# A change to a kernel

A Trainium2 kernel in Tile. Each change is traced through the code before it is run; then its result is given, and at the end why.

## The inputs

From the reference program:

~~~python
kernel_name = 'mk_seq_postln_d1_jaxref_r4_21fde0'
_drawn_inputs = setup_inputs
def setup_inputs(seed: int=0):
    np.random.seed(seed)
    _w = jnp.asarray
    def _L0_attn_setup():
        import jax, jax.numpy as jnp
        import numpy as np
        D_MODEL = 512
        NUM_HEADS = 16
        HEAD_DIM = D_MODEL // NUM_HEADS
        def _rotary(x, head_dim):
            T = x.shape[-2]
            pos = jnp.arange(T, dtype=jnp.float32)[:, None]
            dim = jnp.arange(head_dim // 2, dtype=jnp.float32)[None, :]
            angle = pos * (1.0 / jnp.power(10000.0, 2.0 * dim / head_dim))
            cos = jnp.cos(angle)
            sin = jnp.sin(angle)
            x1 = x[..., :head_dim // 2]
            x2 = x[..., head_dim // 2:]
            return jnp.concatenate([x1 * cos - x2 * sin, x2 * cos + x1 * sin], axis=-1)
        key = jax.random.key(seed)
        ks = jax.random.split(key, 9)
        B, T, D, H, HD = (2, 512, D_MODEL, NUM_HEADS, HEAD_DIM)
        s = 1.0 / np.sqrt(D)
        return {'x': jax.random.normal(ks[0], (B, T, D), jnp.float32), 'Wq': jax.random.normal(ks[1], (D, D), jnp.float32) * s, 'bq': jnp.zeros((D,), jnp.float32), 'Wk': jax.random.normal(ks[2], (D, HD), jnp.float32) * s, 'bk': jnp.zeros((HD,), jnp.float32), 'Wv': jax.random.normal(ks[3], (D, HD), jnp.float32) * s, 'bv': jnp.zeros((HD,), jnp.float32), 'Wo': jax.random.normal(ks[4], (D, D), jnp.float32) * s, 'bo': jnp.zeros((D,), jnp.float32)}
    _L0_attn_in = _L0_attn_setup()
    def _L0_ffn_setup():
        import jax, jax.numpy as jnp
        import numpy as np
        EPS = 1e-08
        def _quantize(w):
            gamma = jnp.mean(jnp.abs(w))
            return jnp.clip(jnp.round(w / (gamma + EPS)), -1.0, 1.0)
        def _bitlinear(x, w):
            return jnp.matmul(x, _quantize(w).T)
        key = jax.random.key(seed)
        k1, k2, k3, k4 = jax.random.split(key, 4)
        d, h = (512, 1408)
        x = jax.random.normal(k1, (4, 512, d), dtype=jnp.float32)
        w1 = jax.random.normal(k2, (h, d), dtype=jnp.float32)
        w2 = jax.random.normal(k3, (h, d), dtype=jnp.float32)
        w3 = jax.random.normal(k4, (d, h), dtype=jnp.float32)
        return {'x': x, 'w1': w1, 'w2': w2, 'w3': w3}
    _L0_ffn_in = _L0_ffn_setup()
    _d = {'L0_attn_x': _L0_attn_in['x'], 'L0_attn_Wq': _L0_attn_in['Wq'], 'L0_attn_bq': _L0_attn_in['bq'], 'L0_attn_Wk': _L0_attn_in['Wk'], 'L0_attn_bk': _L0_attn_in['bk'], 'L0_attn_Wv': _L0_attn_in['Wv'], 'L0_attn_bv': _L0_attn_in['bv'], 'L0_attn_Wo': _L0_attn_in['Wo'], 'L0_attn_bo': _L0_attn_in['bo'], 'L0_ffn_w1': _L0_ffn_in['w1'], 'L0_ffn_w2': _L0_ffn_in['w2'], 'L0_ffn_w3': _L0_ffn_in['w3']}
    _x0 = _d['L0_attn_x']
    _d['L0_attn_x'] = jax.random.normal(jax.random.fold_in(jax.random.key(seed), 1), (4, 512, 512), dtype=_x0.dtype)
    del _x0
    return _d
def setup_inputs(seed=0):
    import zlib
    import numpy as np
    out = dict(_drawn_inputs(seed))
    spreads = {'L0_attn_bq': (0.0, 0.553),
     'L0_attn_bk': (0.0, 0.764),
     'L0_attn_bv': (0.0, 0.1),
     'L0_attn_bo': (0.0, 0.1)}
    factors = {}
    for name, (base, spread) in spreads.items():
        noise = np.random.default_rng([zlib.crc32(name.encode()), seed]).standard_normal(out[name].shape)
        drawn = base * np.exp(spread * noise) if base else spread * noise
        out[name] = jnp.asarray(drawn.astype(out[name].dtype))
    for name, factor in factors.items():
        out[name] = (out[name] * factor).astype(out[name].dtype)
    return out
~~~

## The kernel

This version passes the check below.

~~~python
from contextlib import ExitStack
import concourse.bass as bass
import concourse.tile as tile
from concourse import mybir
from concourse.bass import ts
from concourse.masks import make_identity
from concourse._compat import with_exitstack
F32 = mybir.dt.float32
F32R = mybir.dt.float32r
BF16 = mybir.dt.bfloat16
AF = mybir.ActivationFunctionType
ALU = mybir.AluOpType
AX = mybir.AxisListType
PSUM = bass.MemoryType.PSUM
DRAM = bass.MemoryType.DRAM
P = 128
HD = 32
HALF = HD // 2
LN_EPS = 1e-5
Q_EPS = 1e-8
@with_exitstack
def postln_block(
    ctx: ExitStack,
    tc: tile.TileContext,
    x: bass.AP,
    xT: bass.AP,
    wq: bass.AP,
    bq: bass.AP,
    wkv: bass.AP,
    bkv: bass.AP,
    wo: bass.AP,
    bo: bass.AP,
    wf: bass.AP,
    cos: bass.AP,
    sin: bass.AP,
    out: bass.AP,
):
    nc = tc.nc
    B, T, D = x.shape
    NC = D // P
    NT = T // P
    NF = wf.shape[1]
    NG = P // HD
    SCALE = 1.0 / float(HD) ** 0.5
    W = 512
    const = ctx.enter_context(tc.tile_pool(name="const", bufs=1))
    small = ctx.enter_context(tc.tile_pool(name="small", bufs=2))
    work = ctx.enter_context(tc.tile_pool(name="work", bufs=2))
    xp = ctx.enter_context(tc.tile_pool(name="xp", bufs=8))
    hp = ctx.enter_context(tc.tile_pool(name="hp", bufs=12))
    wp = ctx.enter_context(tc.tile_pool(name="wp", bufs=4))
    esp = ctx.enter_context(tc.tile_pool(name="esp", bufs=6))
    dram = ctx.enter_context(tc.tile_pool(name="dram", bufs=1, space=DRAM))
    ps_sc = ctx.enter_context(tc.tile_pool(name="ps_sc", bufs=2, space=PSUM))
    ps_acc = ctx.enter_context(tc.tile_pool(name="ps_acc", bufs=1, space=PSUM))
    ps_mm = ctx.enter_context(tc.tile_pool(name="ps_mm", bufs=2, space=PSUM))
    pin = tc.keep_in_program_order
    def mm(out, lhsT, rhs, start, stop):
        tc.keep_in_program_order(nc.tensor.matmul(out, lhsT=lhsT, rhs=rhs, start=start, stop=stop))
    def transpose(out, in_, identity):
        tc.keep_in_program_order(nc.tensor.transpose(out, in_, identity))
    ident = const.tile([P, P], F32, name="ident")
    make_identity(nc, ident)
    ones = const.tile([P, P], F32, name="ones")
    nc.gpsimd.memset(ones, 1.0)
    ones_r = const.tile([P, P], F32R, name="ones_r")
    nc.gpsimd.memset(ones_r.bitcast(F32), 1.0)
    eps_t = const.tile([P, 1], F32, name="eps_t")
    nc.gpsimd.memset(eps_t, LN_EPS)
    wkv_sb = const.tile([P, NC, P], F32, name="wkv_sb")
    wq_sb = const.tile([P, NC, D], F32, name="wq_sb")
    wo_sb = const.tile([P, NC, D], F32, name="wo_sb")
    bq_sb = const.tile([P, NC], F32, name="bq_sb")
    bkv_sb = const.tile([P, 1], F32, name="bkv_sb")
    bo_sb = const.tile([P, D], F32, name="bo_sb")
    cos_sb = const.tile([P, T], F32, name="cos_sb")
    sin_sb = const.tile([P, T], F32, name="sin_sb")
    class Batch:
        pass
    batches = [Batch() for _ in range(B)]
    def load_xT(b):
        batches[b].xT = work.tile([P, NC, T], F32, tag="xT", name="xT", bufs=1)
        for c in range(NC):
            nc.sync.dma_start(out=batches[b].xT[:, c, :], in_=xT[b, :, c, :])
    nc.sync.dma_start(out=wkv_sb, in_=wkv.rearrange("(c p) m -> p c m", p=P))
    load_xT(0)
    nc.sync.dma_start(out=bkv_sb, in_=bkv)
    nc.sync.dma_start(out=bq_sb, in_=bq)
    nc.sync.dma_start(out=cos_sb, in_=cos)
    nc.sync.dma_start(out=sin_sb, in_=sin)
    for c in range(NC):
        nc.sync.dma_start(out=wq_sb[:, c, :], in_=wq[ts(c, P), :])
    kept = [[dram.tile([P, W], F32R, name=f"w{m}_{f}") for f in range(NF)] for m in range(3)]
    def quantized():
        jobs = [(m, last, f) for m in range(3) for last in (False, True) for f in range(NF)]
        raws, part, hi = {}, {}, {}
        def load(k):
            if k < len(jobs):
                m, _, f = jobs[k]
                raws[k] = wp.tile([P, W], F32, tag="wd", name="raw", bufs=6)
                nc.sync.dma_start(out=raws[k], in_=wf[m, f])
        AHEAD = 4
        for k in range(AHEAD):
            load(k)
        for k, (m, last, f) in enumerate(jobs):
            load(k + AHEAD)
            raw = raws.pop(k)
            if not last:
                if f == 0:
                    part[m] = small.tile([P, NF], F32, tag="part", name="part")
                junk = small.tile([P, W], BF16, tag="sgn", name="junk")
                pin(nc.scalar.activation(junk, raw, AF.Abs, accum_out=part[m][:, f : f + 1]))
                if f == NF - 1:
                    row = small.tile([P, 1], F32, tag="row", name="row")
                    nc.vector.tensor_reduce(row, part[m], AX.X, ALU.add)
                    pg = ps_mm.tile([P, 1], F32, tag="mm", name="pg")
                    mm(pg, ones, row, True, True)
                    gamma = small.tile([P, 1], F32, tag="gamma", name="gamma")
                    nc.vector.tensor_scalar(gamma, pg, 1.0 / (NF * W * P), Q_EPS, ALU.mult, ALU.add)
                    hi[m] = small.tile([P, 1], F32, tag="hi", name="hi")
                    nc.vector.tensor_scalar(hi[m], gamma, 0.5, None, ALU.mult)
            else:
                sgn = small.tile([P, W], BF16, tag="sgn", name="sgn")
                pin(nc.scalar.activation(sgn, raw, AF.Sign, bias=hi[m]))
                q = wp.tile([P, W], F32R, tag="wg", name="q")
                pin(nc.vector.scalar_tensor_tensor(q, raw, hi[m], sgn, ALU.is_gt, ALU.min))
                nc.sync.dma_start(out=kept[m][f].bitcast(F32), in_=q.bitcast(F32))
            yield
    swap = [(i + HALF) % HD for i in range(HD)]
    def rotated(outs, src, bias, r, n, pool):
        w = work.tile([P, T], F32, tag="rot_b", name="w")
        a = work.tile([P, T], F32, tag="rot_c", name="a", bufs=1)
        if pool:
            nc.gpsimd.tensor_tensor(a[0:n], r[0:n], cos_sb[0:n], ALU.mult)
        else:
            nc.vector.scalar_tensor_tensor(a[0:n], src[0:n], bias[0:n], cos_sb[0:n], ALU.add, ALU.mult)
        nc.vector.stream_shuffle(w[0:n], r[0:n], swap)
        nc.vector.tensor_tensor(w[0:n], w[0:n], sin_sb[0:n], ALU.mult)
        for out, rows in outs:
            nc.vector.tensor_tensor(out, a[rows], w[rows], ALU.add)
    def project_in(b):
        s = batches[b]
        n = P - HD
        pk = ps_mm.tile([P, T], F32, tag="mm", name="pk")
        for c in range(NC):
            mm(pk, wkv_sb[:, c, :], s.xT[:, c, :], c == 0, c == NC - 1)
            if c == 1:
                yield -1.8
        kv = work.tile([P, T], F32, tag="rot_a", name="kv")
        nc.scalar.activation(kv, pk, AF.Identity, bias=bkv_sb)
        s.kT = work.tile([P, T], F32, tag="kT", name="kT")
        rotated(
            [(s.kT[0:n], slice(0, n)), (s.kT[n:P], slice(0, HD))], pk, bkv_sb, kv, n, b == 0
        )
        yield 1.8
        s.qT = work.tile([P, NC, T], F32, tag="qT", name="qT")
        s.q_ready = 0
        for c in range(NC):
            pq = ps_mm.tile([P, T], F32, tag="mm", name="pq")
            for d in range(NC):
                mm(pq, wq_sb[:, d, ts(c, P)], s.xT[:, d, :], d == 0, d == NC - 1)
                if d == 1:
                    yield -1.8
            r = work.tile([P, T], F32, tag="rot_a", name="r")
            nc.scalar.activation(r, pq, AF.Identity, bias=bq_sb[:, c : c + 1])
            rotated(
                [(s.qT[:, c, :], slice(0, P))], pq, bq_sb[:, c : c + 1], r, P, b == 0
            )
            if c == 0:
                pv = ps_mm.tile([P, NT, HD], F32, tag="mm", name="pv")
                for t in range(NT):
                    transpose(pv[:, t, :], kv[n:P, ts(t, P)], ident[n:P, n:P])
                s.v = work.tile([P, NT, HD], F32, tag="v", name="v")
                nc.scalar.copy(s.v, pv)
            s.q_ready = c + 1
            yield 1.8
        if b + 1 < B:
            load_xT(b + 1)
    def maxima(b, c, t):
        s = batches[b]
        assert s.q_ready > c
        if t == 0:
            s.mx[c] = small.tile([P, NG, NT], F32, tag="mx", name="mx")
        for j in range(2):
            ps = ps_sc.tile([P, 2, T], F32, tag="sc", name="ps")
            for i in range(2):
                rows = ts(2 * j + i, HD)
                mm(ps[:, i, :], s.qT[rows, c, ts(t, P)], s.kT[rows, :], True, True)
            with tc.high_priority():
                nc.vector.tensor_reduce(s.mx[c][:, 2 * j : 2 * j + 2, t], ps, AX.X, ALU.max)
    def spread(b, c):
        s = batches[b]
        pm = ps_mm.tile([NG * NT, P], F32, tag="mm", name="pm")
        transpose(pm, s.mx[c].rearrange("p i t -> p (i t)"), ident)
        m = small.tile([NG * NT, 2, P], F32R, tag="m", name="m")
        mH, mL = m[:, 0, :], m[:, 1, :]
        nc.scalar.mul(mH, pm, -1.0)
        nc.vector.scalar_tensor_tensor(mL, pm, -1.0, mH.bitcast(F32), ALU.mult, ALU.subtract)
        s.negm[c] = work.tile([P, T], F32R, tag="negm", name="negm", bufs=3)
        rows = dram.tile([2, NG, T], F32, tag="rows", name="rows", bufs=3)
        nc.sync.dma_start(
            out=rows.rearrange("n i (t k) -> (i t) n k", k=P), in_=m.bitcast(F32)
        )
        for n in range(2):
            nc.sync.dma_start(
                out=s.negm[c].bitcast(F32).rearrange("(i r) k -> i r k", r=HD)[:, n],
                in_=rows[n],
            )
    def scores(b, c, t):
        s = batches[b]
        pss = []
        for j in range(2):
            ps = ps_sc.tile([P, 2, T], F32, tag="sc", name="ps")
            pss.append(ps)
            for i in range(2):
                rows = ts(2 * j + i, HD)
                mm(ps[:, i, :], s.kT[rows, ts(t, P)], s.qT[rows, c, :], True, False)
        for j, ps in enumerate(pss):
            for i in range(2):
                rows = slice(HD * (2 * j + i), HD * (2 * j + i) + 2)
                mm(ps[:, i, :], ones_r[rows, :], s.negm[c][rows, :], False, True)
        es = []
        for j, ps in enumerate(pss):
            e = esp.tile([P, 2, T], F32, tag="es", name="es")
            with tc.high_priority():
                nc.scalar.activation(e, ps, AF.Exp, scale=SCALE)
            es.append(e)
        if b > 0:
            if t == 0:
                s.first = es
            elif t == 1:
                s.total = [work.tile([P, 2, T], F32, tag=f"total{j}", name="total", bufs=1) for j in range(2)]
                for j in range(2):
                    nc.gpsimd.tensor_tensor(s.total[j], s.first[j], es[j], ALU.add)
            else:
                for j in range(2):
                    nc.gpsimd.tensor_tensor(s.total[j], s.total[j], es[j], ALU.add)
        return es
    def columns(out, left, right, start, stop):
        for i in range(NG):
            mm(out[ts(i, HD), :], left, right[i // 2][:, i % 2, :], start, stop)
    def weigh(b, c, t, es):
        s = batches[b]
        if t == 0:
            s.acc = ps_acc.tile([P, T], F32, tag="acc", name="acc")
            s.ctxT[c] = work.tile([P, T], F32, tag="ctxT", name="ctxT", bufs=6)
        columns(s.acc, s.v[:, t, :], es, t == 0, t == NT - 1)
        if b == 0:
            if t == 0:
                s.den = ps_acc.tile([P, T], F32, tag="den", name="den")
            columns(s.den, ones[:, 0:HD], es, t == 0, t == NT - 1)
        if t == NT - 1:
            nc.scalar.copy(s.ctxT[c], s.acc)
    def normalize(b, c):
        s = batches[b]
        if b > 0:
            s.den = ps_acc.tile([P, T], F32, tag="den", name="den")
            columns(s.den, ones[:, 0:HD], s.total, True, True)
        sums = work.tile([P, T], F32, tag="sums", name="sums", bufs=1)
        nc.scalar.copy(sums, s.den)
        flat = [dram.tile([NG, T], F32, tag=f"flat{i}", name="flat", bufs=3) for i in range(2)]
        nc.sync.dma_start(out=flat[0], in_=sums.rearrange("(i r) k -> i r k", r=HD)[:, 0])
        few = small.tile([P, NG * T // P], F32, tag="few", name="few")
        nc.sync.dma_start(out=few, in_=flat[0].rearrange("i (r j) -> (i r) j", r=HD))
        pin(nc.vector.reciprocal(few, few))
        nc.sync.dma_start(out=flat[1].rearrange("i (r j) -> (i r) j", r=HD), in_=few)
        rden = work.tile([P, T], F32, tag="rden", name="rden", bufs=1)
        for i in range(NG):
            nc.sync.dma_start(out=rden[ts(i, HD), :], in_=flat[1][i].partition_broadcast(HD))
        yield
        pin(nc.vector.tensor_tensor(s.ctxT[c], s.ctxT[c], rden, ALU.mult))
    def layernorm(hs, mv):
        rstd = small.tile([P, NT], F32, tag="rstd", name="rstd")
        nc.scalar.activation(rstd, mv[:, :, 1], AF.Sqrt, bias=eps_t)
        nc.vector.reciprocal(rstd, rstd)
        shift = small.tile([P, NT], F32, tag="shift", name="shift")
        nc.vector.scalar_tensor_tensor(shift, mv[:, :, 0], -1.0, rstd, ALU.mult, ALU.mult)
        for t, h in enumerate(hs):
            nc.scalar.activation(
                h, h, AF.Identity, bias=shift[:, t : t + 1], scale=rstd[:, t : t + 1]
            )
    def stats(h, mv, t):
        st = small.tile([P, 6], F32, tag="st", name="st", bufs=4)
        nc.vector.bn_stats(st, h)
        nc.vector.bn_aggr(mv[:, t, :], st)
    def load_x(b):
        batches[b].x = []
        for t in range(NT):
            xt = xp.tile([P, D], F32, tag="x", name="xt")
            nc.sync.dma_start(out=xt, in_=x[b, ts(t, P), :])
            nc.gpsimd.tensor_tensor(xt, xt, bo_sb, ALU.add)
            batches[b].x.append(xt)
    def project_out(b):
        s = batches[b]
        mv = small.tile([P, NT, 2], F32, tag="mv", name="mv")
        for t in range(NT):
            po = ps_mm.tile([P, D], F32, tag="mm", name="po")
            for c in range(NC):
                mm(po, s.ctxT[c][:, ts(t, P)], wo_sb[:, c, :], c == 0, c == NC - 1)
                if c == 1:
                    yield -1.8
            nc.vector.tensor_tensor(s.x[t], s.x[t], po, ALU.add)
            stats(s.x[t], mv, t)
            if t == NT - 1:
                layernorm(s.x, mv)
            yield 1.8
    def split(head, tail, whole):
        nc.scalar.copy(head, whole)
        nc.vector.tensor_tensor(tail, whole, head.bitcast(F32), ALU.subtract)
    def feed_forward(b):
        s = batches[b]
        y = [work.tile([P, NC, T], F32R, tag=f"y{i}", name=f"y{i}", bufs=1) for i in range(2)]
        for t in range(NT):
            pt = ps_mm.tile([P, NC, P], F32, tag="mm", name="pt")
            for c in range(NC):
                transpose(pt[:, c, :], s.x[t][:, ts(c, P)], ident)
            split(y[0][:, :, ts(t, P)], y[1][:, :, ts(t, P)], pt)
            yield 0.9
        mv = small.tile([P, NT, 2], F32, tag="mv2", name="mv2")
        half = (NF + 1) // 2
        for fs in (range(half), range(half, NF)):
            h = []
            for f in fs:
                ps = []
                for m in range(2):
                    w = wp.tile([P, NC, P], F32R, tag="wg", name="wg")
                    nc.sync.dma_start(
                        out=w.bitcast(F32).rearrange("p c m -> p (c m)"),
                        in_=kept[m][f].bitcast(F32),
                    )
                    g = ps_mm.tile([P, T], F32, tag="mm", name="gu")
                    for c in range(NC):
                        for i, part in enumerate(y):
                            mm(g, w[:, c, :], part[:, c, :], c == 0 and i == 0, c == NC - 1 and i == 1)
                    ps.append(g)
                    if m == 0:
                        th = work.tile([P, T], F32, tag="th", name="th")
                        nc.scalar.activation(th, g, AF.Tanh, scale=0.5)
                        yield 1.9
                hw = work.tile([P, T], F32, tag="hw", name="hw")
                nc.vector.scalar_tensor_tensor(hw, th, 1.0, ps[1], ALU.add, ALU.mult)
                parts = [hp.tile([P, T], F32R, tag="h", name=f"h{i}") for i in range(2)]
                split(*parts, hw)
                h.append(parts)
                yield 1.9
            w3 = []
            for f in fs:
                w = wp.tile([P, W], F32R, tag="wd", name="wd", bufs=6)
                nc.sync.dma_start(out=w.bitcast(F32), in_=kept[2][f].bitcast(F32))
                w3.append(w)
            for t in range(NT):
                po = ps_mm.tile([P, D], F32, tag="mm", name="po")
                for n, w in enumerate(w3):
                    for i in range(2):
                        mm(
                            po,
                            h[n][i][:, ts(t, P)],
                            w,
                            n == 0 and i == 0,
                            n == len(w3) - 1 and i == 1,
                        )
                nc.vector.scalar_tensor_tensor(s.x[t], po, 0.5, s.x[t], ALU.mult, ALU.add)
                if fs[0]:
                    stats(s.x[t], mv, t)
                    if t == NT - 1:
                        layernorm(s.x, mv)
                        for u in range(NT):
                            nc.sync.dma_start(out=out[b, ts(u, P), :], in_=s.x[u])
                yield 0.24 * 2 * len(w3)
    class Fill:
        def __init__(self):
            self.gens, self.first, self.due, self.open = [], [], 0.0, False
        def add(self, gen):
            self.gens.append(gen)
        def add_first(self, gen):
            self.first.append(gen)
        def one(self):
            if not self.open:
                self.gens, self.first = self.first + self.gens, []
            while self.gens:
                length = next(self.gens[0], None)
                if length is not None:
                    self.open = length < 0
                    return abs(length)
                self.gens.pop(0)
            return None
        def draw(self, us):
            self.due += us
            while self.due > 0.9:
                length = self.one()
                if length is None:
                    self.due = 0.0
                    break
                self.due -= length
    weights = quantized()
    def quantize(n=2):
        for _ in range(n):
            next(weights, None)
    for s in batches:
        s.negm, s.mx, s.ctxT = {}, {}, {}
    steps = [(b, c, t) for b in range(B) for c in range(NC) for t in range(NT)]
    LEAD = 6
    PER = NC * NT
    fill = Fill()
    fill.add(project_in(0))
    while not getattr(batches[0], "q_ready", 0):
        fill.one()
    nc.sync.dma_start(out=wo_sb, in_=wo.rearrange("(c p) m -> p c m", p=P))
    nc.sync.dma_start(out=bo_sb, in_=bo.partition_broadcast(P))
    fill.add(project_in(1))
    def find_maxima(n):
        if n >= len(steps):
            return
        b, c, t = steps[n]
        while batches[b].q_ready <= c:
            fill.one()
        maxima(*steps[n])
    for n in range(LEAD):
        find_maxima(n)
        quantize()
        fill.draw(1.8)
        if n == NT:
            spread(*steps[n - 1][:2])
    def feed(b):
        fill.add_first(project_out(b))
        fill.add(feed_forward(b))
    last = None
    late = []
    for n, (b, c, t) in enumerate(steps):
        if n % PER == 0:
            pace = 1.8 if b == 0 else (6.0 if b + 1 < B else 4.2)
        while late and n >= late[0][0]:
            late.pop(0)[1]()
        es = scores(b, c, t)
        if last is not None:
            weigh(*last)
        last = (b, c, t, es)
        if t == NT - 1:
            g = normalize(b, c)
            late.append((n + 2, lambda g=g: next(g)))
            late.append((n + 3, lambda g=g: next(g, None)))
            if c == NC - 1:
                late.append((n + 3, lambda b=b: feed(b)))
        if c == NC // 2 and t == 0:
            load_x(b)
        fill.draw(0.4 * pace)
        find_maxima(n + LEAD)
        quantize()
        fill.draw(0.6 * pace)
        m = n + LEAD
        if m % NT == 0 and m < len(steps) + 1:
            spread(*steps[m - 1][:2])
        if c == 0 and t == 0 and 0 < b < B - 1:
            fill.add_first(project_in(b + 1))
    weigh(*last)
    fill.draw(4.0)
    fill.draw(4.0)
    for when, do in late:
        fill.draw(4.0)
        do()
    while fill.one() is not None:
        pass
def kernel(
    L0_attn_x, L0_attn_Wq, L0_attn_bq, L0_attn_Wk, L0_attn_bk, L0_attn_Wv, L0_attn_bv,
    L0_attn_Wo, L0_attn_bo, L0_ffn_w1, L0_ffn_w2, L0_ffn_w3,
):
    import numpy as np
    import concourse.bacc as bacc
    from concourse.bass_utils import run_bass_kernel_spmd
    f32 = np.float32
    B, T, D = L0_attn_x.shape
    F = L0_ffn_w1.shape[0]
    NC, NF = D // P, F // P
    pos = np.arange(T, dtype=f32)[:, None]
    dim = np.arange(HALF, dtype=f32)[None, :]
    angle = pos * (f32(1.0) / np.power(f32(10000.0), f32(2.0) * dim / f32(HD)))
    c, s = np.cos(angle).T, np.sin(angle).T
    cos = np.tile(np.concatenate([c, c]), (P // HD, 1))
    sin = np.tile(np.concatenate([-s, s]), (P // HD, 1))
    def tiles(w):
        return np.asarray(w).reshape(NF, P, NC, P).transpose(0, 3, 2, 1).reshape(NF, P, D)
    wk, wv = np.asarray(L0_attn_Wk), np.asarray(L0_attn_Wv)
    bk, bv = np.asarray(L0_attn_bk), np.asarray(L0_attn_bv)
    ins = {
        "x": L0_attn_x,
        "xT": np.asarray(L0_attn_x).reshape(B, T, NC, P).transpose(0, 3, 2, 1),
        "wq": L0_attn_Wq,
        "bq": np.asarray(L0_attn_bq).reshape(-1, P).T,
        "wkv": np.concatenate([wk, wk, wk, wv], axis=1),
        "bkv": np.concatenate([bk, bk, bk, bv])[:, None],
        "wo": L0_attn_Wo,
        "bo": L0_attn_bo,
        "wf": np.stack(
            [tiles(L0_ffn_w1), tiles(L0_ffn_w2), np.asarray(L0_ffn_w3).T.reshape(NF, P, D)]
        ),
        "cos": cos,
        "sin": sin,
    }
    nc = bacc.Bacc("TRN2", target_bir_lowering=False, num_devices=1)
    arrays, args = {}, []
    for name, a in ins.items():
        a = np.ascontiguousarray(a)
        arrays[f"in_{name}"] = a
        args.append(
            nc.dram_tensor(f"in_{name}", a.shape, mybir.dt.from_np(a.dtype), kind="ExternalInput").ap()
        )
    args.append(nc.dram_tensor("out_0", L0_attn_x.shape, F32, kind="ExternalOutput").ap())
    with tile.TileContext(nc) as tc:
        postln_block(tc, *args)
    r = run_bass_kernel_spmd(nc, [arrays], core_ids=[0])
    return r.results[0]["out_0"]
~~~

## The check

Each version is built for the chip and then run in the instruction-level simulator with its race detector on. The run must end, and the outputs must be finite and agree with the reference within bounds. A version can fail by a data race, a semaphore race, a deadlock, NaN or inf, wrong values, a read of memory that it has not written, or a refusal by the build. The simulator fills memory that was never written with NaN and refuses most reads of bytes that still belong to an earlier tile. Tile gives a tile its slot at its first write; tiles of one tag take their slots in the order in which the code first writes them, while other ready work may be reordered; a deadlock over slots is found when the kernel is built. The race detector takes semaphore waits and drains, with what follows from them, as order. Queue order serves between TensorE's matmuls and transposes, except in the row-tile case below; on another engine it does not order a compute instruction's write after an earlier compute instruction's read, whatever the distance. It also counts as data races, when nothing orders them, two engines on one PSUM bank and 32-partition quadrant, reads included; two matmuls from different row tiles of one tiling mode into one bank and quadrant; and two Pool instructions in which different Q7 cores both read or both write the same 16 partitions, the cores being counted from each operand's start partition. A wait on an engine's compute instruction covers its earlier compute instructions. Most reads of SBUF or PSUM bytes last written under another tensor's name are refused, padding included.

## Change 1, to the kernel above

~~~diff
--- before.py
+++ after.py
@@ -47,7 +47,7 @@
     small = ctx.enter_context(tc.tile_pool(name="small", bufs=2))
     work = ctx.enter_context(tc.tile_pool(name="work", bufs=2))
     xp = ctx.enter_context(tc.tile_pool(name="xp", bufs=8))
-    hp = ctx.enter_context(tc.tile_pool(name="hp", bufs=12))
+    hp = ctx.enter_context(tc.tile_pool(name="hp", bufs=8))
     wp = ctx.enter_context(tc.tile_pool(name="wp", bufs=4))
     esp = ctx.enter_context(tc.tile_pool(name="esp", bufs=6))
     dram = ctx.enter_context(tc.tile_pool(name="dram", bufs=1, space=DRAM))
@@ -57,6 +57,8 @@
     pin = tc.keep_in_program_order
     def mm(out, lhsT, rhs, start, stop):
         tc.keep_in_program_order(nc.tensor.matmul(out, lhsT=lhsT, rhs=rhs, start=start, stop=stop))
+    def move(out, in_):
+        pin(nc.sync.dma_start(out=out, in_=in_))
     def transpose(out, in_, identity):
         tc.keep_in_program_order(nc.tensor.transpose(out, in_, identity))
     ident = const.tile([P, P], F32, name="ident")
@@ -81,15 +83,15 @@
     def load_xT(b):
         batches[b].xT = work.tile([P, NC, T], F32, tag="xT", name="xT", bufs=1)
         for c in range(NC):
-            nc.sync.dma_start(out=batches[b].xT[:, c, :], in_=xT[b, :, c, :])
-    nc.sync.dma_start(out=wkv_sb, in_=wkv.rearrange("(c p) m -> p c m", p=P))
+            move(batches[b].xT[:, c, :], xT[b, :, c, :])
+    move(wkv_sb, wkv.rearrange("(c p) m -> p c m", p=P))
     load_xT(0)
-    nc.sync.dma_start(out=bkv_sb, in_=bkv)
-    nc.sync.dma_start(out=bq_sb, in_=bq)
-    nc.sync.dma_start(out=cos_sb, in_=cos)
-    nc.sync.dma_start(out=sin_sb, in_=sin)
+    move(bkv_sb, bkv)
+    move(bq_sb, bq)
+    move(cos_sb, cos)
+    move(sin_sb, sin)
     for c in range(NC):
-        nc.sync.dma_start(out=wq_sb[:, c, :], in_=wq[ts(c, P), :])
+        move(wq_sb[:, c, :], wq[ts(c, P), :])
     kept = [[dram.tile([P, W], F32R, name=f"w{m}_{f}") for f in range(NF)] for m in range(3)]
     def quantized():
         jobs = [(m, last, f) for m in range(3) for last in (False, True) for f in range(NF)]
@@ -97,9 +99,9 @@
         def load(k):
             if k < len(jobs):
                 m, _, f = jobs[k]
-                raws[k] = wp.tile([P, W], F32, tag="wd", name="raw", bufs=6)
-                nc.sync.dma_start(out=raws[k], in_=wf[m, f])
-        AHEAD = 4
+                raws[k] = wp.tile([P, W], F32, tag="wd", name="raw", bufs=5)
+                nc.gpsimd.dma_start(out=raws[k], in_=wf[m, f])
+        AHEAD = 3
         for k in range(AHEAD):
             load(k)
         for k, (m, last, f) in enumerate(jobs):
@@ -124,7 +126,7 @@
                 pin(nc.scalar.activation(sgn, raw, AF.Sign, bias=hi[m]))
                 q = wp.tile([P, W], F32R, tag="wg", name="q")
                 pin(nc.vector.scalar_tensor_tensor(q, raw, hi[m], sgn, ALU.is_gt, ALU.min))
-                nc.sync.dma_start(out=kept[m][f].bitcast(F32), in_=q.bitcast(F32))
+                nc.gpsimd.dma_start(out=kept[m][f].bitcast(F32), in_=q.bitcast(F32))
             yield
     swap = [(i + HALF) % HD for i in range(HD)]
     def rotated(outs, src, bias, r, n, pool):
@@ -148,13 +150,12 @@
                 yield -1.8
         kv = work.tile([P, T], F32, tag="rot_a", name="kv")
         nc.scalar.activation(kv, pk, AF.Identity, bias=bkv_sb)
-        s.kT = work.tile([P, T], F32, tag="kT", name="kT")
+        s.kT = work.tile([P, T], F32, tag="kT", name="kT", bufs=3)
         rotated(
             [(s.kT[0:n], slice(0, n)), (s.kT[n:P], slice(0, HD))], pk, bkv_sb, kv, n, b == 0
         )
         yield 1.8
-        s.qT = work.tile([P, NC, T], F32, tag="qT", name="qT")
-        s.q_ready = 0
+        s.qT = []
         for c in range(NC):
             pq = ps_mm.tile([P, T], F32, tag="mm", name="pq")
             for d in range(NC):
@@ -163,29 +164,28 @@
                     yield -1.8
             r = work.tile([P, T], F32, tag="rot_a", name="r")
             nc.scalar.activation(r, pq, AF.Identity, bias=bq_sb[:, c : c + 1])
+            s.qT.append(work.tile([P, T], F32, tag="qT", name="qT", bufs=10))
             rotated(
-                [(s.qT[:, c, :], slice(0, P))], pq, bq_sb[:, c : c + 1], r, P, b == 0
+                [(s.qT[c], slice(0, P))], pq, bq_sb[:, c : c + 1], r, P, b == 0
             )
             if c == 0:
                 pv = ps_mm.tile([P, NT, HD], F32, tag="mm", name="pv")
                 for t in range(NT):
                     transpose(pv[:, t, :], kv[n:P, ts(t, P)], ident[n:P, n:P])
-                s.v = work.tile([P, NT, HD], F32, tag="v", name="v")
+                s.v = work.tile([P, NT, HD], F32, tag="v", name="v", bufs=3)
                 nc.scalar.copy(s.v, pv)
-            s.q_ready = c + 1
             yield 1.8
         if b + 1 < B:
             load_xT(b + 1)
     def maxima(b, c, t):
         s = batches[b]
-        assert s.q_ready > c
         if t == 0:
             s.mx[c] = small.tile([P, NG, NT], F32, tag="mx", name="mx")
         for j in range(2):
             ps = ps_sc.tile([P, 2, T], F32, tag="sc", name="ps")
             for i in range(2):
                 rows = ts(2 * j + i, HD)
-                mm(ps[:, i, :], s.qT[rows, c, ts(t, P)], s.kT[rows, :], True, True)
+                mm(ps[:, i, :], s.qT[c][rows, ts(t, P)], s.kT[rows, :], True, True)
             with tc.high_priority():
                 nc.vector.tensor_reduce(s.mx[c][:, 2 * j : 2 * j + 2, t], ps, AX.X, ALU.max)
     def spread(b, c):
@@ -197,15 +197,13 @@
         nc.scalar.mul(mH, pm, -1.0)
         nc.vector.scalar_tensor_tensor(mL, pm, -1.0, mH.bitcast(F32), ALU.mult, ALU.subtract)
         s.negm[c] = work.tile([P, T], F32R, tag="negm", name="negm", bufs=3)
+        yield
         rows = dram.tile([2, NG, T], F32, tag="rows", name="rows", bufs=3)
-        nc.sync.dma_start(
-            out=rows.rearrange("n i (t k) -> (i t) n k", k=P), in_=m.bitcast(F32)
-        )
+        move(rows.rearrange("n i (t k) -> (i t) n k", k=P), m.bitcast(F32))
+        yield
         for n in range(2):
-            nc.sync.dma_start(
-                out=s.negm[c].bitcast(F32).rearrange("(i r) k -> i r k", r=HD)[:, n],
-                in_=rows[n],
-            )
+            move(s.negm[c].bitcast(F32).rearrange("(i r) k -> i r k", r=HD)[:, n], rows[n])
+        yield
     def scores(b, c, t):
         s = batches[b]
         pss = []
@@ -214,7 +212,7 @@
             pss.append(ps)
             for i in range(2):
                 rows = ts(2 * j + i, HD)
-                mm(ps[:, i, :], s.kT[rows, ts(t, P)], s.qT[rows, c, :], True, False)
+                mm(ps[:, i, :], s.kT[rows, ts(t, P)], s.qT[c][rows, :], True, False)
         for j, ps in enumerate(pss):
             for i in range(2):
                 rows = slice(HD * (2 * j + i), HD * (2 * j + i) + 2)
@@ -258,17 +256,22 @@
             columns(s.den, ones[:, 0:HD], s.total, True, True)
         sums = work.tile([P, T], F32, tag="sums", name="sums", bufs=1)
         nc.scalar.copy(sums, s.den)
+        yield
         flat = [dram.tile([NG, T], F32, tag=f"flat{i}", name="flat", bufs=3) for i in range(2)]
-        nc.sync.dma_start(out=flat[0], in_=sums.rearrange("(i r) k -> i r k", r=HD)[:, 0])
+        move(flat[0], sums.rearrange("(i r) k -> i r k", r=HD)[:, 0])
+        yield
         few = small.tile([P, NG * T // P], F32, tag="few", name="few")
-        nc.sync.dma_start(out=few, in_=flat[0].rearrange("i (r j) -> (i r) j", r=HD))
+        move(few, flat[0].rearrange("i (r j) -> (i r) j", r=HD))
+        yield
         pin(nc.vector.reciprocal(few, few))
-        nc.sync.dma_start(out=flat[1].rearrange("i (r j) -> (i r) j", r=HD), in_=few)
+        move(flat[1].rearrange("i (r j) -> (i r) j", r=HD), few)
+        yield
         rden = work.tile([P, T], F32, tag="rden", name="rden", bufs=1)
         for i in range(NG):
-            nc.sync.dma_start(out=rden[ts(i, HD), :], in_=flat[1][i].partition_broadcast(HD))
+            move(rden[ts(i, HD), :], flat[1][i].partition_broadcast(HD))
         yield
         pin(nc.vector.tensor_tensor(s.ctxT[c], s.ctxT[c], rden, ALU.mult))
+        yield
     def layernorm(hs, mv):
         rstd = small.tile([P, NT], F32, tag="rstd", name="rstd")
         nc.scalar.activation(rstd, mv[:, :, 1], AF.Sqrt, bias=eps_t)
@@ -287,9 +290,17 @@
         batches[b].x = []
         for t in range(NT):
             xt = xp.tile([P, D], F32, tag="x", name="xt")
-            nc.sync.dma_start(out=xt, in_=x[b, ts(t, P), :])
+            move(xt, x[b, ts(t, P), :])
             nc.gpsimd.tensor_tensor(xt, xt, bo_sb, ALU.add)
             batches[b].x.append(xt)
+    def split(head, tail, whole):
+        nc.scalar.copy(head, whole)
+        nc.vector.tensor_tensor(tail, whole, head.bitcast(F32), ALU.subtract)
+    def load_weight(m, f):
+        tag, bufs = ("wd", 5) if m == 2 else ("wg", 4)
+        w = wp.tile([P, W], F32R, tag=tag, name=tag, bufs=bufs)
+        move(w.bitcast(F32), kept[m][f].bitcast(F32))
+        return w
     def project_out(b):
         s = batches[b]
         mv = small.tile([P, NT, 2], F32, tag="mv", name="mv")
@@ -304,50 +315,50 @@
             if t == NT - 1:
                 layernorm(s.x, mv)
             yield 1.8
-    def split(head, tail, whole):
-        nc.scalar.copy(head, whole)
-        nc.vector.tensor_tensor(tail, whole, head.bitcast(F32), ALU.subtract)
-    def feed_forward(b):
-        s = batches[b]
-        y = [work.tile([P, NC, T], F32R, tag=f"y{i}", name=f"y{i}", bufs=1) for i in range(2)]
+        yield 0
+        yield 0
+        while b and not batches[b - 1].y_done:
+            yield 0
+        s.y = [work.tile([P, NC, T], F32R, tag=f"y{i}", name=f"y{i}", bufs=1) for i in range(2)]
+        s.y_done = False
         for t in range(NT):
             pt = ps_mm.tile([P, NC, P], F32, tag="mm", name="pt")
             for c in range(NC):
                 transpose(pt[:, c, :], s.x[t][:, ts(c, P)], ident)
-            split(y[0][:, :, ts(t, P)], y[1][:, :, ts(t, P)], pt)
+            split(s.y[0][:, :, ts(t, P)], s.y[1][:, :, ts(t, P)], pt)
             yield 0.9
+        s.w = [load_weight(m, 0) for m in range(2)] + [load_weight(0, 1)]
+        fill.add(feed_forward(b))
+    def feed_forward(b):
+        s = batches[b]
         mv = small.tile([P, NT, 2], F32, tag="mv2", name="mv2")
-        half = (NF + 1) // 2
-        for fs in (range(half), range(half, NF)):
-            h = []
+        after = [(m, f) for f in range(NF) for m in range(2)][3:]
+        for first in range(0, NF, 4):
+            fs = range(first, min(first + 4, NF))
+            h, w3 = [], []
             for f in fs:
                 ps = []
                 for m in range(2):
-                    w = wp.tile([P, NC, P], F32R, tag="wg", name="wg")
-                    nc.sync.dma_start(
-                        out=w.bitcast(F32).rearrange("p c m -> p (c m)"),
-                        in_=kept[m][f].bitcast(F32),
-                    )
+                    w = s.w.pop(0).rearrange("p (c m) -> p c m", c=NC)
+                    if after:
+                        s.w.append(load_weight(*after.pop(0)))
                     g = ps_mm.tile([P, T], F32, tag="mm", name="gu")
                     for c in range(NC):
-                        for i, part in enumerate(y):
+                        for i, part in enumerate(s.y):
                             mm(g, w[:, c, :], part[:, c, :], c == 0 and i == 0, c == NC - 1 and i == 1)
                     ps.append(g)
                     if m == 0:
                         th = work.tile([P, T], F32, tag="th", name="th")
                         nc.scalar.activation(th, g, AF.Tanh, scale=0.5)
                         yield 1.9
+                w3.append(load_weight(2, f))
                 hw = work.tile([P, T], F32, tag="hw", name="hw")
                 nc.vector.scalar_tensor_tensor(hw, th, 1.0, ps[1], ALU.add, ALU.mult)
                 parts = [hp.tile([P, T], F32R, tag="h", name=f"h{i}") for i in range(2)]
                 split(*parts, hw)
                 h.append(parts)
+                s.y_done = f == NF - 1
                 yield 1.9
-            w3 = []
-            for f in fs:
-                w = wp.tile([P, W], F32R, tag="wd", name="wd", bufs=6)
-                nc.sync.dma_start(out=w.bitcast(F32), in_=kept[2][f].bitcast(F32))
-                w3.append(w)
             for t in range(NT):
                 po = ps_mm.tile([P, D], F32, tag="mm", name="po")
                 for n, w in enumerate(w3):
@@ -360,30 +371,40 @@
                             n == len(w3) - 1 and i == 1,
                         )
                 nc.vector.scalar_tensor_tensor(s.x[t], po, 0.5, s.x[t], ALU.mult, ALU.add)
-                if fs[0]:
+                if fs[-1] == NF - 1:
                     stats(s.x[t], mv, t)
                     if t == NT - 1:
                         layernorm(s.x, mv)
-                        for u in range(NT):
-                            nc.sync.dma_start(out=out[b, ts(u, P), :], in_=s.x[u])
                 yield 0.24 * 2 * len(w3)
+        for t in range(NT):
+            move(out[b, ts(t, P), :], s.x[t])
     class Fill:
         def __init__(self):
-            self.gens, self.first, self.due, self.open = [], [], 0.0, False
+            self.gens, self.urgent, self.due, self.turn, self.open = [], [], 0.0, True, None
         def add(self, gen):
             self.gens.append(gen)
-        def add_first(self, gen):
-            self.first.append(gen)
+        def next_of(self, gens):
+            while gens:
+                length = next(gens[0], None)
+                if length is not None:
+                    self.open = gens if length < 0 else None
+                    return abs(length)
+                gens.pop(0)
+            return None
         def one(self):
-            if not self.open:
-                self.gens, self.first = self.first + self.gens, []
-            while self.gens:
-                length = next(self.gens[0], None)
-                if length is not None:
-                    self.open = length < 0
-                    return abs(length)
-                self.gens.pop(0)
-            return None
+            if self.open is not None:
+                return self.next_of(self.open)
+            while True:
+                length = None
+                if self.urgent and self.turn:
+                    self.turn = False
+                    length = self.next_of(self.urgent)
+                    if length:
+                        return length
+                self.turn = True
+                length = self.next_of(self.gens)
+                if length is not None or not self.urgent:
+                    return length
         def draw(self, us):
             self.due += us
             while self.due > 0.9:
@@ -392,72 +413,71 @@
                     self.due = 0.0
                     break
                 self.due -= length
+    fill = Fill()
     weights = quantized()
-    def quantize(n=2):
+    def quantize(n):
         for _ in range(n):
             next(weights, None)
     for s in batches:
-        s.negm, s.mx, s.ctxT = {}, {}, {}
+        s.negm, s.mx, s.ctxT, s.qT = {}, {}, {}, []
     steps = [(b, c, t) for b in range(B) for c in range(NC) for t in range(NT)]
     LEAD = 6
     PER = NC * NT
-    fill = Fill()
-    fill.add(project_in(0))
-    while not getattr(batches[0], "q_ready", 0):
-        fill.one()
-    nc.sync.dma_start(out=wo_sb, in_=wo.rearrange("(c p) m -> p c m", p=P))
-    nc.sync.dma_start(out=bo_sb, in_=bo.partition_broadcast(P))
-    fill.add(project_in(1))
+    late = []
+    slot = 0
+    def next_slot(us):
+        nonlocal slot
+        slot += 1
+        for entry in list(late):
+            if slot >= entry[0] and next(entry[1], "end") == "end":
+                late.remove(entry)
+        fill.draw(us)
     def find_maxima(n):
         if n >= len(steps):
             return
         b, c, t = steps[n]
-        while batches[b].q_ready <= c:
+        while len(batches[b].qT) <= c:
             fill.one()
-        maxima(*steps[n])
+        maxima(b, c, t)
+        if t == NT - 1:
+            late.append((slot + 1, spread(b, c)))
+    def feed(b):
+        fill.urgent.append(project_out(b))
+        if b + 3 < B:
+            fill.add(project_in(b + 3))
+        yield
+    fill.add(project_in(0))
+    while not batches[0].qT:
+        fill.one()
+    fill.add(project_in(1))
+    fill.add(project_in(2))
     for n in range(LEAD):
         find_maxima(n)
-        quantize()
-        fill.draw(1.8)
-        if n == NT:
-            spread(*steps[n - 1][:2])
-    def feed(b):
-        fill.add_first(project_out(b))
-        fill.add(feed_forward(b))
+        quantize(2)
+        next_slot(3.0)
+        if n == 0:
+            move(wo_sb, wo.rearrange("(c p) m -> p c m", p=P))
+            move(bo_sb, bo.partition_broadcast(P))
     last = None
-    late = []
     for n, (b, c, t) in enumerate(steps):
-        if n % PER == 0:
-            pace = 1.8 if b == 0 else (6.0 if b + 1 < B else 4.2)
-        while late and n >= late[0][0]:
-            late.pop(0)[1]()
+        pace = (1.8, 3.2, 5.0, 5.0)[min(b, 3)]
         es = scores(b, c, t)
         if last is not None:
             weigh(*last)
         last = (b, c, t, es)
         if t == NT - 1:
-            g = normalize(b, c)
-            late.append((n + 2, lambda g=g: next(g)))
-            late.append((n + 3, lambda g=g: next(g, None)))
+            late.append((slot + 4, normalize(b, c)))
             if c == NC - 1:
-                late.append((n + 3, lambda b=b: feed(b)))
-        if c == NC // 2 and t == 0:
+                late.append((slot + 10, feed(b)))
+        if c == NC - 1 and t == 0:
             load_x(b)
-        fill.draw(0.4 * pace)
+        next_slot(0.4 * pace if b else 0)
         find_maxima(n + LEAD)
-        quantize()
-        fill.draw(0.6 * pace)
-        m = n + LEAD
-        if m % NT == 0 and m < len(steps) + 1:
-            spread(*steps[m - 1][:2])
-        if c == 0 and t == 0 and 0 < b < B - 1:
-            fill.add_first(project_in(b + 1))
+        quantize(4)
+        next_slot(0.6 * pace if b else pace)
     weigh(*last)
-    fill.draw(4.0)
-    fill.draw(4.0)
-    for when, do in late:
-        fill.draw(4.0)
-        do()
+    while late:
+        next_slot(4.0)
     while fill.one() is not None:
         pass
 def kernel(
~~~

### Trace

1. The hunks in order.
 - `hp` goes from 12 to 8 slots.
 - `move` pins a sync DMA in program order; the constant loads and `load_xT` use it.
 - Raw weight loads and `kept` stores move to `nc.gpsimd`; tag `wd` has 5 slots, `AHEAD` is 3.
 - `kT` and `v` get 3 slots; `qT` becomes [P, T] tiles in 10 slots.
 - `spread` and `normalize` become multi-yield generators with pinned DMAs.
 - `load_x` loads are pinned; `load_weight` is new (tags `wd` 5, `wg` 4).
 - `project_out` also writes `s.y`, waits for `y_done` and queues `feed_forward`; the latter has groups of 4, 4, 3 blocks, with its out moves after the last group.
 - `Fill` alternates `urgent` and `gens`; the driver uses slots, new paces, and `load_x` at `c == NC - 1`.

2. SBUF space per partition: `hp` -8 KiB, `wd` -2, `kT` +2, `qT` 16 to 20 KiB (+4), `v` +0.5. The net is -3.5 KiB. PSUM is unchanged: 4 + 2 + 2 banks. Closed.

3. Are GpSimd DMAs legal here? `raws[k]` is F32 from `wf`; `q.bitcast(F32)` goes to `kept[m][f].bitcast(F32)`. There is no cast, and both sides are SBUF or DRAM. Closed.

4. Is `kept` traced as written before it is read? There are 66 jobs; 12 go in the lead and 4 per step after it, so step 13 ends them. The first `load_weight` follows `feed(0)`, much later. Closed by `quantize(4)`.

5. Does `spread` deliver `negm` in time? For c=1, the last maxima (number 7) is traced at step 1. Piece 1 runs in that step's second slot, pieces 2 and 3 in step 2. `scores` needs it at step 4. For c=0 the pieces fall at lead trips 3, 4 and 5. Closed.

6. Does `normalize` read `den` before it is replaced? At step 3, `slot` = S and the entry is S+4. Steps 3 and 4 consume S+1 to S+4, so piece 1 runs at the end of step 4, after `weigh` of step 3 and before `weigh` of step 4, which happens at step 5. For `b > 0`, `s.total` is replaced only in `scores` of the counterpart of step 5 (t = 1). The `ctxT` multiply is at S+9, `feed` at S+10. Closed.

7. The `h` and weight slots. A group needs at most 8 `h` tiles, and their readers are traced before the next group. For `wg`, the popped tile, two waiting and one new make 4. For `wd`, 4 of 5 are held. The readers that free each reused slot are traced ahead of the pinned load. Closed.

8. Can `yield 0` spin for ever? In `one`, a zero from `urgent` falls through to `gens`, where `feed_forward(b - 1)` advances until `s.y_done = f == NF - 1` holds. Closed.

9. `ctxT` has 6 slots. Batch 1, c=2 is copied at step 28 and needs `ctxT[0]` of batch 0. `feed(0)` fires in the second slot of step 19. Draws up to step 28 are 1.92 + 9·3.2 = 30.7. The first half of t=3 in `project_out(0)` needs about 23.4, or 27.0 with an extra `project_in(3)` unit first. It is traced in time. Closed.

10. The `x` tag: `xp` has 8 slots, 4 per batch. `load_x(2)` runs at n = 32 + 12 = 44 and writes the 9th tile, so `batches[0].x[0]` must be released. Its last accessor is `move(out[b, ts(t, P), :], s.x[t])`, at the end of `feed_forward(0)`. The load is now `move(xt, ...)`, pinned on the same sync queue. Question: is `feed_forward(0)` fully traced before step 44?

11. Work queued from `feed(0)` on:
 - `project_out(0)`: 4·3.6 + 4·0.9 = 18.0.
 - `project_in(3)`: 5·3.6 = 18.0, queued in `gens` ahead of `feed_forward(0)`.
 - `feed_forward(0)`: 11·3.8 = 41.8, plus 4·(1.92 + 1.92 + 1.44) = 21.12, so 62.9.
 
 The total is 98.9, assuming `gens` was empty at step 19; leftovers would only add to it.

12. Draws before `feed(1)`: 1.92 in step 19, 12·3.2 = 38.4 in steps 20 to 31, 15 in steps 32 to 34 and 2.0 in step 35's first slot, 57.3 in all. After the 36.0 of other work, `feed_forward(0)` is about 21.3 along.

13. Draws from step 35's second slot to step 43: 3.0 + 8·5.0 = 43.0. `project_out(1)` is in `urgent` and alternates with it, taking 14.4 before it reaches its `y_done` wait. `feed_forward(0)` gets about 28.6, reaching 49.9 of 62.9. `draw` lets the trace stray from the sum by only about 1 us, so the shortfall of 13 stands.

14. Could `find_maxima` force extra progress? It calls `fill.one()` only while `len(batches[b].qT) <= c`. Batch 3 is first asked for at step 42, and `project_in(3)` came before `feed_forward(0)` in `gens`. Nothing is forced between steps 19 and 44.

15. State at step 44: group 3 (f = 8, 9, 10) begins at 45.8, so 49.9 lies near f=9. Still untraced are `load_weight(2, f)` calls, remaining `load_weight(*after.pop(0))` calls, the group's `po` matmuls, the final layernorm and the out moves. `load_x(2)` is traced ahead of them all.

16. The cycle: the pinned load of batch 2's first `xt` needs the slot of batch 0's `x[0]`. That slot needs batch 0's out move, which stands later in the pinned sync order. The weight loads needed to compute that data also stand behind the blocked load. The earlier unpinned `nc.sync.dma_start` could be set behind them; `move` cannot. No engine timing breaks this cycle, because both ends are fixed by program order and slot count.

17. Weighing: steps 2 to 9 found no space fault, illegal operand, early read or lost den value. Step 16 is certain on every schedule, since the order of tracing is fixed by the Python counters. The build should meet the cycle while allocating slots, before any simulation. The forecast is a deadlock over the `x` slots at `load_x(2)`. What uncertainty remains is in the pace arithmetic, which has 13 us of margin.

Verdict before the run: it deadlocks (chance of passing: 5 in 100).

### Result

The version deadlocked.

~~~text
DeadlockException: Deadlock detected!
Tile xt_3069 (needed by I-3070, InstDMACopy from kernel.py::61) is waiting for a slot of tag 'x' of pool 'xp' (bufs=8); all of that tag's slots are held by xt_1234, xt_1237, xt_1240, xt_1243, xt_1997, xt_2000, xt_2003, xt_2006.
If the tiles on a line above must be live at the same time, raise bufs= for their tag or give some of them another tag.
  line 528, in kernel: with tile.TileContext(nc) as tc:
~~~

## Trying a fix

Step 16 of the trace found this: `xt_3069` is batch 2's first tile from `load_x(2)`, and the eight holders, `xt_1234` to `xt_2006`, are batches 0 and 1 in `bufs=8`. A repair must trace batch `b - 2`'s out moves before each later `load_x(b)`, 3 included.

~~~diff
--- before.py
+++ after.py
@@ -379,4 +379,5 @@
         for t in range(NT):
             move(out[b, ts(t, P), :], s.x[t])
+        s.stored = True
     class Fill:
         def __init__(self):
@@ -421,4 +422,5 @@
     for s in batches:
         s.negm, s.mx, s.ctxT, s.qT = {}, {}, {}, []
+        s.stored = False
     steps = [(b, c, t) for b in range(B) for c in range(NC) for t in range(NT)]
     LEAD = 6
@@ -471,4 +473,6 @@
                 late.append((slot + 10, feed(b)))
         if c == NC - 1 and t == 0:
+            while b > 1 and not batches[b - 2].stored:
+                fill.one()
             load_x(b)
         next_slot(0.4 * pace if b else 0)
~~~

The loop draws the rest of `feed_forward(b - 2)`, out moves included, before the pinned load, so the `x` slots no longer depend on paces. That generator is reachable through `fill`, so the loop ends. Space is unchanged; `xp` with 12 slots would add 8 KiB. The extra units use `ps_mm` in their usual order and only bring readers of `ctxT` forward. The remaining risk is a later slot wait or a race that the build failure hid. Chance of passing: 80 in 100.

The patched version passed the check.

The run confirms that tracing batch `b - 2`'s out moves first breaks the slot cycle. The patched version was not run on a chip. The patch cures the fault and keeps the pinned queue. It gives up pacing there: units forced by `fill.one()` are not charged to `due`. "A repair must trace" is too strong, since unpinning the load in `load_x` together with the moves traced after it is another way to break the cycle, though it was not tried. "only bring readers of `ctxT` forward" is false: weight loads and stores move too.

## Why change 1 failed

The deciding rule comes from the code and the check's text: where every DMA on a queue is pinned, as on the sync queue here, a load cannot be set behind a store traced after it on that queue, and the tiles of one tag are first written in the order in which the code writes them. The load therefore waits for a slot that is freed only by something behind it in the same pinned order.

Before the change the `x` loads and the out stores were plain `nc.sync.dma_start` calls. The load was not pinned, and `load_x(2)` came at step 40, after batch 0's out stores and the weight loads that it waited for had been traced.

On a chip. The build stops while the instructions are being ordered, so no program exists and nothing reaches a chip.

The trace in hindsight. The forecast of a deadlock was right, and by the true cause. Steps 10 to 16 decided it, and their sums hold. Step 11's assumption that `gens` was empty was not needed, since leftovers only worsen the shortfall.

Step 9 counts nine steps of draws, 20 to 28. That is the right span although the `ctxT` copy is traced before step 28 draws: the copy is not pinned, and the first pinned matmul that needs it is the next `acc` one, traced in step 29.

The failing build did not test the data claims of steps 4 to 6. The patched version, which leaves those lines alone, passed the check.

To carry over. When loads and stores of one slot-limited tag are pinned on one queue, count whether the store that frees the oldest slot, and every pinned load it depends on, is traced before the load that reuses it. If a pacing scheme decides that order, sum its draws up to that step, or make the code wait for the store to be traced.
